# A change to a kernel

A Trainium2 kernel in raw Bass. Each change is traced through the code before it is run; then its result is given, and at the end why.

## The inputs

From the reference program:

~~~python
kernel_name = 'mk_sandwich_d1_jaxref_r8_2d8a92'
~~~

The reference program's inputs, by name, type and shape:

~~~text
L0_attn_x: float32 [2, 1024, 128]
L0_attn_w_in: float32 [384, 128]
L0_attn_kernel_offsets: float32 [16, 16]
L0_attn_kernel_amplitudes: float32 [16, 16]
L0_attn_kernel_sharpness: float32 [16, 16]
L0_ffn_ln1_w: float32 [128]
L0_ffn_ln1_b: float32 [128]
L0_ffn_w_qkv: float32 [128, 384]
L0_ffn_w_proj: float32 [128, 128]
L0_ffn_ln2_w: float32 [128]
L0_ffn_ln2_b: float32 [128]
L0_ffn_gate_w: float32 [128, 8]
L0_ffn_gate_b: float32 [8]
L0_ffn_w1: float32 [8, 128, 512]
L0_ffn_w2: float32 [8, 512, 128]
~~~

## The kernel

This version passes the check below. Parts that the changes do not touch are left out, as marked.

~~~python
import concourse.bass as bass
from concourse import mybir
from contextlib import ExitStack
import numpy as np
def sandwich_kernel(nc, x, w_in, offsets, amplitudes, sharpness, ln1_w, ln1_b, w_qkv, w_proj,
                    ln2_w, ln2_b, gate_w, gate_b, w1, w2, out):
    fp32, bf16 = mybir.dt.float32, mybir.dt.bfloat16
    ALU, ACT, AX = mybir.AluOpType, mybir.ActivationFunctionType, mybir.AxisListType
    B, L, D = x.shape
    P = 128
    T = B * L
    TT = T // P
    H = offsets.shape[0]
    NK = offsets.shape[1]
    DH = D // H
    SCALE = float(np.float32(1.0) / np.sqrt(np.float32(DH)))
    EPS = 1e-5
    E, _, HID = w1.shape
    HC = HID // P
    U = B * H
    QB = L // P
    N = 512
    G = T // N
    TG = N // P
    LEAST = -3.0e38
    PAIRS = H // 2
# ... lines 27 to 29 left out
    UB = 8
    TAW = 2 * L - P
    SKW = 2 * L - 32
    VM = 32
    NS = (T - E) // P + E
# ... lines 35 to 38 left out
    qp_dram = [nc.dram_tensor(f"q_parts{a}", (H, DH, 3, T), bf16, kind="Internal").ap() for a in range(2)]
    kp_dram = [nc.dram_tensor(f"k_parts{a}", (H, 3, DH, T), bf16, kind="Internal").ap() for a in range(2)]
    maxima_dram = nc.dram_tensor("maxima_rows", (2, 3 * QB, P), bf16, kind="Internal").ap()
    bias_dram = nc.dram_tensor("bias_rows", (H, 2 * L), fp32, kind="Internal").ap()
    bp_dram = nc.dram_tensor("bias_parts", (H, 3, 2 * L), bf16, kind="Internal").ap()
    with ExitStack() as ctx:
# ... lines 45 to 58 left out
        skew = feat[:, :].bitcast(bf16).rearrange("p (s c) -> p s c", s=2)
        no_use = [y_res[:, n * TG:(n + 1) * TG, :].rearrange("p t d -> p (t d)").bitcast(bf16) for n in range(2)]
        q_ring = [q_rows[:, 0], q_rows[:, 1], more_rows[:, 0, 0], more_rows[:, 0, 1]]
        k_ring = [k_rows[:, 0], k_rows[:, 1], more_rows[:, 1, 0], more_rows[:, 1, 1]]
        prob_mem = sb("prob_mem", [P, 2 * QB * L])
        prob = prob_mem[:, :].rearrange("p (s k q) -> p s k q", s=2, k=QB)
        bias_e = prob_mem[:, 0:4096].rearrange("p (t n) -> p t n", t=2)
        rel_pos = prob_mem[:, 4096:6144]
        bias_row = prob_mem[:, 6144:6144 + N]
        bias_rest = prob_mem[:, 6144 + N:6144 + 2 * N]
        bias_parts = prob_mem[:, 7168:7168 + 3 * N // 2].bitcast(bf16).rearrange("p (t n) -> p t n", t=3)
# ... lines 70 to 72 left out
        at = [0]
        def inside(n):
            at[0] += n
            return prob_mem[:, at[0] - n:at[0]]
# ... lines 77 to 82 left out
        assert at[0] <= 2 * QB * L
        v_ring = sb("v_ring", [P, 2, TT, VM])
        o_ring = sb("o_ring", [P, 2, L // 4])
# ... lines 86 to 95 left out
        amp_sel = sb("amp_sel", [P, 2, VM])
        ident = sb("ident", [P, P])
        ident_b = sb("ident_b", [P, P], bf16)
# ... lines 99 to 106 left out
        flip = sb("flip", [96, 32], bf16)
        unit_max = sb("unit_max", [P, 2, QB])
        max_rest = sb("max_rest", [P, 2, QB])
        max_parts = sb("max_parts", [P, 2, 3 * QB], bf16)
        max_rows = sb("max_rows", [3 * QB, 2, P], bf16)
# ... lines 112 to 114 left out
        before = sb("before", [P, P], bf16)
# ... lines 116 to 124 left out
        tiles_of = sb("tiles_of", [P, E, 1])
        pairs_ef = sb("pairs_ef", [P, E, E])
        first_tile = sb("first_tile", [P, E, 1])
        end_tile = sb("end_tile", [P, E, 1])
        place = sb("place", [P, TT, E])
        slot_f = sb("slot_f", [P, TT])
        at_least = sb("at_least", [P, TT, NS + 1])
        in_tile = sb("in_tile", [P, TT, NS])
        slot_tile = sb("slot_tile", [P, TT])
        place_in_tile = sb("place_in_tile", [P, TT])
        numbers = sb("numbers", [P, TT, 2, NS], bf16)
        slot_token = sb("slot_token", [P, NS])
        unused = sb("unused", [P, NS])
        gather_u = sb("gather_u", [P, NS], mybir.dt.uint32)
        ended = sb("ended", [P, NS, E])
        expert_f = sb("expert_f", [P, NS])
        expert_u = sb("expert_u", [P, NS], mybir.dt.uint32)
# ... lines 142 to 149 stand in the diff
        bias_loaded = sem("bias_loaded")
        w_in_loaded = sem("w_in_loaded")
        weights_loaded = sem("weights_loaded")
        moe_loaded = sem("moe_loaded")
        consts_ready = sem("consts_ready")
        pool_step = sem("pool_step")
        ident_ready = sem("ident_ready")
        mask_ready = sem("mask_ready")
        ones_ready = sem("ones_ready")
        flip_ready = sem("flip_ready")
        sharp_ready = sem("sharp_ready")
        amp_ready = sem("amp_ready")
        bias_sq = sem("bias_sq")
        bias_exp = sem("bias_exp")
        bias_mm = sem("bias_mm")
        bias_out = sem("bias_out")
        bias_stored = sem("bias_stored")
# ... lines 167 to 193 left out
        sa_done = [sem(f"sa{a}_done") for a in range(2)]
        max_done = [sem(f"max{a}_done") for a in range(2)]
        sb_done = [sem(f"sb{a}_done") for a in range(2)]
        exp_done = [sem(f"exp{a}_done") for a in range(2)]
        v_ready = [sem(f"v{a}_ready") for a in range(2)]
        av_done = [sem(f"av{a}_done") for a in range(2)]
        o_ready = [sem(f"o{a}_ready") for a in range(2)]
        unit_t_mm = [sem(f"unit{a}_t_mm") for a in range(2)]
        unit_recip = [sem(f"unit{a}_recip") for a in range(2)]
        unit_scaled = [sem(f"unit{a}_scaled") for a in range(2)]
        split_step = [sem(f"split{a}_step") for a in range(2)]
        max_t_mm = [sem(f"max{a}_t_mm") for a in range(2)]
        max_copied = [sem(f"max{a}_copied") for a in range(2)]
# ... lines 207 to 227 left out
        down_mm = sem("down_mm")
        y_ready = sem("y_ready")
        y_scattered = sem("y_scattered")
        y_loaded = [sem(f"y_loaded{g}") for g in range(G)]
        y_added = [sem(f"y_added_{e}") for e in ("dve", "pool")]
        out_ready = sem("out_ready")
        out_stored = sem("out_stored")
        past_wait_dve = sem("past_wait_dve")
        past_wait_pool = sem("past_wait_pool")
        ACT_TILES = (1, 2, 2, 1, 1, 2)
        def act_tiles_before(n):
            return G * sum(ACT_TILES[:n])
        def dve_tiles_before(n):
            return n * TT - act_tiles_before(n)
        def norm_group_out(eng, n, g):
            eng.wait_ge(ln_out_dve, dve_tiles_before(n) + (g + 1) * (TG - ACT_TILES[n]))
# ... lines 244 to 251 stand in the diff
        def _(sp):
            x_tiles = x.rearrange("b (t p) d -> p (b t) d", p=P)
            for g in range(G):
                sp.dma_start(x_res[:, g * TG:(g + 1) * TG, :], x_tiles[:, g * TG:(g + 1) * TG, :]).then_inc(x_loaded[g], 16)
                if g == 0:
                    for n, v in enumerate((offsets, amplitudes, sharpness)):
                        sp.dma_start(bias_par[:, n, :], v.rearrange("(t h) k -> (h k) t", t=2)).then_inc(bias_loaded, 16)
            sp.dma_start(w_in_nat[:], w_in.rearrange("(c p) d -> p c d", p=P)).then_inc(w_in_loaded, 16)
            sp.dma_start(w_qkv_sb[:], w_qkv.rearrange("d (c n) -> d c n", c=3)).then_inc(weights_loaded, 16)
            sp.dma_start(w_proj_sb[:], w_proj).then_inc(weights_loaded, 16)
            sp.dma_start(gate_w_sb[:], gate_w).then_inc(weights_loaded, 16)
            sp.dma_start(gate_b_sb[:], bass.AP(gate_b.tensor, gate_b.offset, [[0, P], [1, E]])).then_inc(weights_loaded, 16)
            for n, v in enumerate((ln1_w, ln1_b, ln2_w, ln2_b)):
                sp.dma_start(ln_par[:, n:n + 1], v.rearrange("(d o) -> d o", o=1)).then_inc(weights_loaded, 16)
            def store_bias():
                sp.wait_ge(bias_out, 1)
                for c in range(4):
                    sp.dma_start(bias_dram[:, c * N:(c + 1) * N], bias_row[VM * c:VM * c + H, :]).then_inc(bias_stored, 16)
            def store_parts(a, groups):
                for g in groups:
                    cols = slice(g * N, (g + 1) * N)
# ... lines 273 to 280 left out
                    if a == 0 and g == 1:
                        sp.wait_ge(bias_stored, 16 * 4)
                        for half in range(2):
                            table_of(0, 0, half)
                sp.wait_ge(parts_stored[a], 16 * 4 * (groups[-1] + 1))
            def rows_of(a, h, slot, loaded, which=(0, 1), lo=0, hi=T):
                for s in which:
                    ring = (q_ring, k_ring)[s][slot]
                    one = (qp_dram, kp_dram)[s][a][bass.ds(h, 1), 0, 0, lo:hi]
                    pairs = ([[0, 2], [T, 3 * DH]], [[T, 2 * DH], [0, 3]])[s]
                    last = (qp_dram[a][bass.ds(h, 1), :, 0, lo:hi], kp_dram[a][bass.ds(h, 1), 2, :, lo:hi])[s]
                    for f in range(2):
                        sp.dma_start(ring[f * HP:f * HP + 6 * DH, lo:hi],
                                     bass.AP(one.tensor, one.offset, pairs + [[1, hi - lo]])).then_inc(loaded, 16)
                        sp.dma_start(ring[f * HP + 6 * DH:f * HP + KR, lo:hi],
                                     last.rearrange("o d n -> (o d) n")).then_inc(loaded, 16)
            def first_rows(a):
                store_parts(a, range(G // 2))
                rows_of(a, 0, 0, first_loaded[a], lo=0, hi=L)
                store_parts(a, range(G // 2, G))
                rows_of(a, 0, 0, qk_loaded[a][0], lo=L, hi=T)
            def table_of(h, slot, half):
                row = bias_dram[bass.ds(h, 1), half * HP:half * HP + TAW]
                src = bass.AP(row.tensor, row.offset, [[1, HP], [1, TAW]])
                sp.dma_start(bias_tab[half * HP:(half + 1) * HP, slot, :], src).then_inc(tab_loaded[slot], 16)
            def skew_of(h, slot):
                row = bp_dram[bass.ds(h, 1), 0, 0:SKW]
                src = bass.AP(row.tensor, row.offset, [[2 * L, 3], [1, 32], [1, SKW]])
                sp.dma_start(skew[0:96, slot, 0:SKW], src).then_inc(skew_loaded[slot], 16)
# ... lines 310 to 316 left out
            for half in range(2):
                table_of(1, 1, half)
            sp.wait_ge(bias_split, 4)
            for c in range(4):
                sp.dma_start(bp_dram[:, :, c * N:(c + 1) * N], bias_parts[VM * c:VM * c + H]).then_inc(bias_parts_stored, 16)
# ... lines 322 to 325 left out
            def maxima_of(a, u, ul):
                sp.wait_ge(max_copied[a], u + 1)
                head_slot, b = (ul // B) % 4, ul % B
                sp.dma_start(maxima_dram[ul % 2], max_rows[:, ul % 2, :]).then_inc(mrow_stored[a], 16)
                sp.wait_ge(mrow_stored[a], 16 * (u + 1))
                maxima = maxima_dram[ul % 2].rearrange("(p q) c -> p (q c)", p=3)
                for f in range(2):
                    sp.dma_start(q_ring[head_slot][f * HP + KR:f * HP + KR + 3, b * L + f * N:b * L + (f + 1) * N],
                                 maxima[:, f * N:(f + 1) * N]).then_inc(mrow_loaded[a][ul % 2], 16)
            def stage(a):
# ... lines 336 to 338 left out
                def body(i, first=False, last=False):
                    for ul in range(UB):
                        u = UB * i + ul
                        hl = ul // B
                        if not (last and ul == UB - 1):
                            maxima_of(a, u + 1, ul + 1)
                        if not (first and ul < B):
                            if ul % B == 0:
                                sp.wait_ge(sb_done[a], 2 * QB * u)
                            if not (last and ul >= B):
                                rows_of(a, 4 * i + hl + 3, (hl + 3) % 4, qk_loaded[a][(hl + 3) % 4], which=(ul % B,))
                            if a == 0 and ul % B == 0 and not (last and ul >= UB - B):
                                skew_of(4 * i + hl + 1, (hl + 1) % 2)
                        if a == 0 and not (last and ul >= UB - 2 * B):
                            if ul % B == 0:
                                sp.wait_ge(max_done[0], QB * (u + B))
                            table_of(4 * i + hl + 2, hl % 2, ul % B)
# ... lines 356 to 358 left out
                with sp.Fori(1, U // UB - 1) as i:
                    body(i)
                body(U // UB - 1, last=True)
# ... lines 362 to 379 left out
        def _(pool):
            steps = [0]
            def chain(ins):
                steps[0] += 1
                ins.then_inc(pool_step, 1)
                pool.wait_ge(pool_step, steps[0])
            nc.gpsimd.iota(rel_pos, [[-1, 2 * L]], base=L - 1, channel_multiplier=0,
                           allow_small_or_imprecise_dtypes=True).then_inc(consts_ready, 1)
            chain(nc.gpsimd.memset(ident[:], 0.0))
            chain(nc.gpsimd.affine_select(out=ident[:], in_=ident[:], compare_op=ALU.not_equal, fill=1.0, base=0,
                                          pattern=[[-1, P]], channel_multiplier=1))
            nc.gpsimd.tensor_copy(ident_b[:], ident[:]).then_inc(ident_ready, 1)
            nc.gpsimd.memset(eps_col[:], EPS).then_inc(ident_ready, 1)
            chain(nc.gpsimd.memset(amp_sel[:], 1.0))
            chain(nc.gpsimd.affine_select(out=amp_sel[:], in_=amp_sel[:], compare_op=ALU.is_ge, fill=0.0, base=0,
                                          pattern=[[P, 2], [-NK, VM]], channel_multiplier=1))
            nc.gpsimd.affine_select(out=amp_sel[:], in_=amp_sel[:], compare_op=ALU.is_ge, fill=0.0,
                                    base=NK - 1, pattern=[[-P, 2], [NK, VM]], channel_multiplier=-1).then_inc(mask_ready, 1)
            pool.wait_ge(ident_ready, 2)
            pool.wait_ge(mask_ready, 1)
            for rows in (32, 96):
                chain(nc.gpsimd.memset(k_rows[rows:rows + 32], -1.0))
                chain(nc.gpsimd.memset(more_rows[rows:rows + 32, 1], -1.0))
            chain(nc.gpsimd.memset(v_ring[:], 0.0))
            chain(nc.gpsimd.memset(v_ring[:, :, :, DH:DH + 1], 1.0))
            pool.sem_inc(ones_ready, 1)
            chain(nc.gpsimd.memset(flip[:], 0.0))
            for n in range(3):
                chain(nc.gpsimd.affine_select(out=flip[:], in_=flip[:], compare_op=ALU.not_equal, fill=1.0,
# ... lines 409 to 426 left out
            def v_of(a, h, slot, wait):
                if wait:
                    pool.wait_ge(av_done[a], B * (h - 1))
                pool.sem_inc(past_wait_pool, 1)
                nc.gpsimd.tensor_copy(v_ring[:, slot, :, 0:DH],
# ... lines 432 to 440 left out
            def split_maxima(a, u, slot):
                pool.wait_ge(max_done[a], QB * (u + 1))
                m, r = unit_max[:, slot, :], max_rest[:, slot]
                hi, mid, lo = (max_parts[:, slot, n * QB:(n + 1) * QB] for n in range(3))
# ... lines 445 to 451 left out
            def stage(a):
                pool.wait_ge(v_evac[a], G)
                if a:
                    pool.wait_ge(av_done[0], U)
                split_maxima(a, 0, 0)
                split_maxima(a, 1, 1)
                def body(i, first=False, last=False):
                    for ul in range(UB):
                        if ul % 2 == 0:
                            v_of(a, 4 * i + ul // 2, (ul // 2) % 2, not (first and ul < 4))
                        if not (last and ul >= UB - AU):
                            split_maxima(a, UB * i + ul + AU, ul % 2)
                body(0, first=True)
                with pool.Fori(1, U // UB - 1) as i:
                    body(i)
                body(U // UB - 1, last=True)
            stage(0)
            def add_odd_groups(dst, wait, added):
                for g in range(1, G, 2):
                    ts = slice(g * TG, (g + 1) * TG)
                    wait(g)
# ... lines 473 to 495 left out
        def _(act):
# ... lines 497 to 504 left out
            def projections(a):
                for g in range(G):
                    cols = slice(g * N, (g + 1) * N)
                    act.wait_ge(q_mm[a], g + 1)
                    nc.scalar.activation(parts[:, 0, 0, cols], bank[:, 4 + 2 * (g % 2), :], ACT.Copy,
                                         scale=SCALE).then_inc(part_hi[a], 1)
                    act.wait_ge(k_mm[a], g + 1)
                    nc.scalar.copy(parts[:, 1, 0, cols], bank[:, 5 + 2 * (g % 2), :]).then_inc(part_hi[a], 1)
                    act.wait_ge(v_mm[a], g + 1)
                    nc.scalar.copy(v_nat[:, g * TG:(g + 1) * TG, :],
                                   bank[:, g, :].rearrange("p (t d) -> p t d", t=TG)).then_inc(v_evac[a], 1)
                    for s in range(2):
                        act.wait_ge(part_rest[a], 2 * g + s + 1)
                        nc.scalar.copy(parts[:, s, 1, cols], rest[:, g % 2, s, :]).then_inc(part_mid[a], 1)
            act.wait_ge(consts_ready, 1)
            act.wait_ge(bias_loaded, 48)
            for t in range(2):
                nc.scalar.activation(bias_e[:, t, :], rel_pos, ACT.Square, bias=bias_par[:, 0, t:t + 1]).then_inc(bias_sq, 1)
            act.wait_ge(ident_ready, 2)
            norm_part(0, x_res, norm)
            act.wait_ge(w_t_mm, 1)
            nc.scalar.copy(w_in_t[:].rearrange("p c d -> p (c d)"), bank[:, 4, 0:3 * D]).then_inc(w_t_ready, 1)
            act.wait_ge(sharp_ready, 2)
            for t in range(2):
                act.wait_ge(bias_sq, t + 1)
                nc.scalar.activation(bias_e[:, t, :], bias_e[:, t, :], ACT.Exp,
                                     scale=neg_sharp[:, t:t + 1]).then_inc(bias_exp, 1)
            def evacuate(a, u, slot, wait):
# ... lines 533 to 539 stand in the diff
                    for ul in range(UB):
                        u = UB * i + ul
                        if not (first and ul < 2):
                            act.wait_ge(av_done[a], u - 1)
                        for kb in range(QB):
                            if kb == 2 and not (first and ul < 1):
# ... lines 546 to 552 stand in the diff
                    body(i)
                evacuate(a, U - 1, (U - 1) % 2, True)
            stage(0)
            norm_part(1, norm, norm)
            norm_part(2, x_res, y_res)
            norm_part(3, y_res, norm)
            projections(1)
            stage(1)
            norm_part(4, y_res, norm)
            for g in range(G // 2):
                act.wait_ge(tp_done, 3 * G + g + 1)
                nc.scalar.activation(feat[:, g * N:(g + 1) * N], bank[:, g, :], ACT.Identity, scale=ln_par[:, 2:3],
                                     bias=ln_par[:, 3:4]).then_inc(feat_ready, 1)
            def four_tiles(i, first=False, tiles=4):
                for n in range(tiles):
                    j = 4 * i + n
                    act.wait_ge(up_mm, j + 1)
                    if not (first and n < 2):
                        act.wait_ge(down_mm, j - 1)
                    nc.scalar.activation(hidden[:, n % 2, :, :], bank[:, 2 + n % 2, :].rearrange("p (c n) -> p c n", c=HC),
# ... lines 573 to 579 left out
        def _(dve):
# ... lines 581 to 609 left out
            for t in range(2):
                ins = nc.vector.tensor_scalar(amp_sel[:, t, :], amp_sel[:, t, :], bias_par[:, 1, t:t + 1], None, ALU.mult)
            ins.then_inc(amp_ready, 1)
            def feature_major(a, par=None, groups=range(G), banks=G, ready=feat_ready):
                for g in groups:
                    dve.wait_ge(tp_done, a * G + g + 1)
                    dst, src = feat[:, g * N:(g + 1) * N], bank[:, g % banks, :]
# ... lines 617 to 619 left out
                        nc.vector.tensor_scalar(dst, src, ln_par[:, par:par + 1], ln_par[:, par + 1:par + 2],
                                                ALU.mult, ALU.add).then_inc(ready, 1)
            def projections(a):
                for g in range(G):
                    cols = slice(g * N, (g + 1) * N)
                    for s in range(2):
                        dve.wait_ge(part_hi[a], 2 * g + s + 1)
                        if g >= 2:
                            dve.wait_ge(part_lo[a], 2 * (g - 2) + s + 1)
                        nc.vector.scalar_tensor_tensor(rest[:, g % 2, s, :], bank[:, 4 + 2 * (g % 2) + s, :], SCALE if s == 0 else 1.0,
                                                       parts[:, s, 0, cols], ALU.mult, ALU.subtract).then_inc(part_rest[a], 1)
                    for s in range(2):
                        dve.wait_ge(part_mid[a], 2 * g + s + 1)
                        nc.vector.tensor_tensor(parts[:, s, 2, cols], rest[:, g % 2, s, :], parts[:, s, 1, cols],
                                                ALU.subtract).then_inc(part_lo[a], 1)
                    if a == 0 and g == 0:
                        dve.wait_ge(bias_mm, 1)
# ... lines 637 to 644 stand in the diff
                dve.wait_ge(unit_recip[a], u + 1)
                dve.sem_inc(past_wait_dve, 1)
# ... lines 647 to 655 stand in the diff
                    bias = bass.AP(tab.tensor, tab.offset, [list(tab.ap[0]), [-1, L]])
                    nc.vector.tensor_tensor_reduce(out=no_use[qb % 2], in0=scores, in1=bias, scale=1.0, scalar=LEAST, op0=ALU.add,
# ... lines 658 to 677 stand in the diff
                        done = last and ul >= UB - AU
                        if a == 0 and ul % B == 0 and not done:
# ... lines 680 to 690 stand in the diff
                body(U // UB - 1, last=True)
# ... lines 692 to 698 stand in the diff
                nc.vector.tensor_tensor(x_res[:, ts, :], x_res[:, ts, :], norm[:, ts, :], ALU.add).then_inc(x_added[0], 1)
            norm_apply(1, norm, norm, add_x, range(0, G, 2))
            norm_stats(2, x_res, lambda g: dve.wait_ge(x_added[g % 2], g // 2 + 1))
            norm_apply(2, x_res, y_res)
            norm_stats(3, y_res, lambda g: norm_group_out(dve, 2, g))
            norm_apply(3, y_res, norm)
            dve.wait_ge(weights_loaded, 16 * 8)
            feature_major(1, 0)
            projections(1)
            stage(1)
# ... lines 709 to 715 stand in the diff
                nc.vector.tensor_tensor(y_res[:, ts, :], y_res[:, ts, :],
                                        bank[:, 2 + g, :].rearrange("p (t d) -> p t d", t=TG), ALU.add).then_inc(proj_added, 1)
                dve.wait_ge(proj_added, g + 1)
            norm_stats(4, y_res, add_projection)
            norm_apply(4, y_res, norm)
            feature_major(3, 2, range(G // 2, G), ready=gate_feat_ready)
            n = [0]
            def chain(ins):
                n[0] += 1
                ins.then_inc(gate_step, 1)
                dve.wait_ge(gate_step, n[0])
            dve.wait_ge(moe_consts_ready, 1)
            dve.wait_ge(gate_mm, 1)
            gate_b_all = spread_ap(gate_b_sb[:, :], [0, TT], [1, E])
            order_all = spread_ap(order[:, :], [0, TT], [1, E])
            max_all = spread_ap(gate_max[:, :, :], [1, TT], [0, E])
            hot = onehot[:, 0:TT, :]
            chain(nc.vector.tensor_tensor(gate[:], bank[:, 7, 0:TT * E].rearrange("p (t e) -> p t e", t=TT), gate_b_all, ALU.add))
# ... lines 734 to 739 left out
            rank = bank[:, 6, 0:(TT + 1) * E].rearrange("p (t e) -> p t e", e=E)
# ... lines 741 to 761 left out
            chain(nc.vector.tensor_copy(slot_token[:], bank[:, 7, 0:NS]))
            chain(nc.vector.scalar_tensor_tensor(slot_token[:], bank[:, 7, NS:2 * NS], float(P), slot_token[:], ALU.mult, ALU.add))
# ... lines 764 to 781 left out
            def result(i, n):
# ... lines 783 to 785 left out
                nc.vector.tensor_copy(slot_y[:, bass.ds(j, 1), :].rearrange("p o d -> p (o d)"),
                                      bank[:, 4 + n % 2, 0:D]).then_inc(y_ready, 1)
            def features(i, n):
# ... lines 789 to 793 left out
                nc.vector.tensor_scalar(slot_feat[:, n, :], bank[:, n % 2, 0:P], ln_par[:, 2:3], ln_par[:, 3:4],
                                        ALU.mult, ALU.add).then_inc(slot_t_ready, 1)
            def four_tiles(i, first=False, last=False):
                for n in range(LAST if last else 4):
                    if not (last and n + 1 >= LAST):
                        features(i + (n + 1) // 4, (n + 1) % 4)
                    if not (last and n + 2 >= LAST):
# ... lines 801 to 803 left out
                    elif not first:
# ... lines 805 to 811 left out
            four_tiles(BODIES - 1, last=True)
# ... lines 813 to 824 left out
        def _(pe):
            pe.wait_ge(ident_ready, 1)
            pe.wait_ge(w_in_loaded, 16)
            for c in range(3):
                ins = nc.tensor.transpose(bank[:, 4, c * D:(c + 1) * D], w_in_nat[:, c, :], ident[:])
            ins.then_inc(w_t_mm, 1)
            def keep_warm(n):
                for _ in range(n):
                    nc.tensor.matmul(bank[:, 6, :], ident_b[:], spread_ap(ident_b[:, :], [0, N // P], [1, P]), start=True, stop=True)
            def transposes(a, src, wait):
                for g in range(G):
                    wait(g)
                    for tt in range(TG):
                        ins = nc.tensor.transpose(bank[:, g, tt * P:(tt + 1) * P], src[:, g * TG + tt, :], ident[:])
                    ins.then_inc(tp_done, 1)
            def bias_rows():
# ... lines 841 to 843 left out
                for t in range(2):
                    for c in range(4):
                        ins = nc.tensor.matmul(bank[VM * c:VM * (c + 1), 3, :], amp_sel[:, t, :],
                                               bias_e[:, t, c * N:(c + 1) * N],
                                               start=(t == 0), stop=(t == 1), tile_position=(0, VM * c))
                ins.then_inc(bias_mm, 1)
            def projections(a, wq, wk, wv):
                for g in range(G):
                    cols = slice(g * N, (g + 1) * N)
                    pe.wait_ge(feat_ready, a * G + g + 1)
                    if g >= 2:
                        pe.wait_ge(part_rest[a], 2 * g - 3)
                    nc.tensor.matmul(bank[:, 4 + 2 * (g % 2), :], wq, feat[:, cols], start=True, stop=True).then_inc(q_mm[a], 1)
                    if g >= 2:
                        pe.wait_ge(part_rest[a], 2 * g - 2)
                    nc.tensor.matmul(bank[:, 5 + 2 * (g % 2), :], wk, feat[:, cols], start=True, stop=True).then_inc(k_mm[a], 1)
                    if a == 0 and g == G - 1:
                        pe.wait_ge(bias_out, 1)
                    for tt in range(TG):
                        t = g * TG + tt
                        ins = nc.tensor.matmul(bank[:, g, tt * P:(tt + 1) * P], feat[:, t * P:(t + 1) * P], wv,
                                               start=True, stop=True)
                    ins.then_inc(v_mm[a], 1)
                    if a == 0 and g == 1:
                        bias_rows()
# ... lines 869 to 883 stand in the diff
                return nc.tensor.matmul(SA[slot][:, f, :], q_ring[head_slot][rows, b * L + qb * P:b * L + (qb + 1) * P],
                                        k_ring[head_slot][rows, b * L + f * N:b * L + (f + 1) * N], start=True, stop=True)
            def weigh_v(a, ul, kb, last_inc):
# ... lines 887 to 893 stand in the diff
                    ins.then_inc(av_done[a], 1)
            def before_av(a, i, ul, guard_bank):
                u = 4 * i + ul
# ... lines 897 to 963 stand in the diff
                            if kb < 2:
# ... lines 965 to 977 stand in the diff
                body(U // UB - 1, last=True)
            stage(0)
# ... lines 980 to 986 stand in the diff
            transposes(1, norm, lambda g: norm_group_out(pe, 3, g))
            pe.wait_ge(weights_loaded, 16 * 8)
            projections(1, w_qkv_sb[:, 0, :], w_qkv_sb[:, 1, :], w_qkv_sb[:, 2, :])
            pe.wait_ge(part_rest[1], 2 * G)
            pe.wait_ge(v_evac[1], G)
            stage(1)
            def output_transposes(groups):
                for g in groups:
                    for tt in range(TG):
                        ins = nc.tensor.transpose(bank[:, g % 2, tt * P:(tt + 1) * P], norm[:, g * TG + tt, :], ident[:])
                    ins.then_inc(tp_done, 1)
            def output_projection(groups):
                for g in groups:
                    pe.wait_ge(feat_ready, 2 * G + g + 1)
                    for tt in range(TG):
                        t = g * TG + tt
                        ins = nc.tensor.matmul(bank[:, 2 + g, tt * P:(tt + 1) * P], feat[:, t * P:(t + 1) * P], w_proj_sb[:],
                                               start=True, stop=True)
                    ins.then_inc(proj_mm, 1)
            pe.wait_ge(unit_scaled[1], U - 1)
            output_transposes(range(G // 2))
            pe.wait_ge(exp_done[1], 2 * QB * U)
# ... lines 1009 to 1015 stand in the diff
            pe.wait_ge(ln_stats, 5 * TT)
            keep_warm(WARM)
            transposes(3, norm, lambda g: norm_group_out(pe, 4, g))
            pe.wait_ge(proj_added, G)
            for t in range(TT):
                g = t // TG
                if g < G // 2:
                    pe.wait_ge(feat_ready, 3 * G + g + 1)
                else:
                    pe.wait_ge(gate_feat_ready, g - G // 2 + 1)
                ins = nc.tensor.matmul(bank[:, 7, t * E:(t + 1) * E], feat[:, t * P:(t + 1) * P], gate_w_sb[:], start=True, stop=True)
            ins.then_inc(gate_mm, 1)
            pe.wait_ge(gate_step, 6)
            out_tiles_e = bank[:, 6, 0:(TT + 1) * E]
            nc.tensor.matmul(out_tiles_e, before[:], onehot[:].rearrange("p t e -> p (t e)"), start=True, stop=False)
            for t in range(TT):
                ins = nc.tensor.matmul(out_tiles_e[:, (t + 1) * E:], ones_b[:], spread_ap(onehot[:, t, :], [0, TT - t], [1, E]),
                                       start=False, stop=(t == TT - 1))
            ins.then_inc(rank_mm, 1)
            pe.wait_ge(numbers_ready, 3)
            for t in range(TT):
                ins = nc.tensor.matmul(bank[:, 7, 0:2 * NS], has_place[:, t, :], numbers[:, t].rearrange("p a j -> p (a j)"),
                                       start=(t == 0), stop=(t == TT - 1))
            ins.then_inc(numbers_mm, 1)
            def sorted_rows(i, n):
# ... lines 1041 to 1044 left out
                nc.tensor.transpose(bank[:, n % 2, 0:P], slot_rows[:, n, :], ident[:]).then_inc(slot_t_mm, 1)
            def up(i, n, first):
# ... lines 1047 to 1051 left out
                for c in range(HC):
                    ins = nc.tensor.matmul(bank[:, 2 + n % 2, c * P:(c + 1) * P], w_ring[:, n, c * P:(c + 1) * P],
                                           slot_feat[:, n, :], start=True, stop=True)
                ins.then_inc(up_mm, 1)
            def down(i, n, first):
# ... lines 1057 to 1060 left out
                for c in range(HC):
                    ins = nc.tensor.matmul(bank[:, 4 + n % 2, 0:D], hidden[:, n % 2, c, :],
                                           w_ring[:, n, HID + c * D:HID + (c + 1) * D], start=(c == 0), stop=(c == HC - 1))
                ins.then_inc(down_mm, 1)
            def four_tiles(i, first=False, last=False):
                for n in range(LAST if last else 4):
                    if not (last and n + 1 >= LAST):
# ... lines 1068 to 1071 left out
                    elif not first:
# ... lines 1073 to 1077 left out
            four_tiles(BODIES - 1, last=True)
# ... lines 1079 to 1098 left out
~~~

## The check

Each version is built for the chip and then run in the instruction-level simulator with its race detector on. The run must end, and the outputs must be finite and agree with the reference within bounds. A version can fail by a data race, a semaphore race, a deadlock, NaN or inf, wrong values, a read of memory that it has not written, or a refusal by the build. The simulator fills memory that was never written with NaN and refuses most reads of bytes that still belong to an earlier tile. The race detector takes semaphore waits and drains, with what follows from them, as order. Queue order serves between TensorE's matmuls and transposes, except in the row-tile case below; on another engine it does not order a compute instruction's write after an earlier compute instruction's read, whatever the distance. It also counts as data races, when nothing orders them, two engines on one PSUM bank and 32-partition quadrant, reads included; two matmuls from different row tiles of one tiling mode into one bank and quadrant; and two Pool instructions in which different Q7 cores both read or both write the same 16 partitions, the cores being counted from each operand's start partition. A wait on an engine's compute instruction covers its earlier compute instructions. Most reads of SBUF or PSUM bytes last written under another tensor's name are refused, padding included.

## Change 1, to the kernel above

~~~diff
--- before.py
+++ after.py
@@ -142,8 +142,9 @@
         token_u = sb("token_u", [P, NS], mybir.dt.uint32)
         bank = ctx.enter_context(nc.psum_tensor("bank", [P, 8, N], fp32))
         SA = [bank[:, 0:2, :], bank[:, 2:4, :]]
-        SB = [bank[:, 4, :], bank[:, 5, :]]
-        AV = [bank[:, 6, :], bank[:, 7, :]]
+        SB = [bank[:, 4 + n, :] for n in range(3)]
+        AV = bank[:, 7, 0:L // 4]
+        LAST_OUT = bank[:, 4, 0:2 * P]
         def spread_ap(ap, *dims):
             return bass.AP(ap.tensor, ap.offset, [list(ap.ap[0])] + [list(d) for d in dims])
         x_loaded = [sem(f"x_loaded{g}") for g in range(G)]
@@ -244,8 +245,17 @@
             eng.wait_ge(ln_out_act, act_tiles_before(n) + (g + 1) * ACT_TILES[n])
         WARM = 12
         MAX_AT = 2
-        max_t = [bank[0:3 * QB, 6 + n, L // 4:L // 4 + P // 2].bitcast(bf16) for n in range(2)]
+        max_t = [SA[n][0:3 * QB, 1, 0:P // 2].bitcast(bf16) for n in range(2)]
         AU = 2
+        def sa_slot(ul, kb):
+            return (ul * (QB + 1) + kb + (kb > MAX_AT)) % 2
+        def out_slot(ul):
+            return (ul * (QB + 1) + MAX_AT + 1) % 2
+        HALVES = 2 * QB * UB
+        def sb_before(n):
+            if n >= 3:
+                return 3
+            return next(d for d in range(1, HALVES) if (HALVES + n - d) % HALVES % 3 == n and n - d < 0)
         ctx.enter_context(nc.allow_non_contiguous_dma(reason="head rows and skewed tables"))
         block = ctx.enter_context(nc.Block())
         @block.sync
@@ -533,7 +543,7 @@
                 act.wait_ge(av_done[a], u + 1)
                 if wait:
                     act.wait_ge(unit_t_mm[a], u - 1)
-                nc.scalar.copy(o_ring[:, slot, :], AV[slot][:, 0:L // 4]).then_inc(o_ready[a], 1)
+                nc.scalar.copy(o_ring[:, slot, :], AV).then_inc(o_ready[a], 1)
             projections(0)
             def stage(a):
                 def body(i, first=False):
@@ -546,7 +556,8 @@
                                 evacuate(a, u - 1, (ul - 1) % 2, not (first and ul < 3))
                             for half in range(2):
                                 act.wait_ge(sb_done[a], 2 * (QB * u + kb) + half + 1)
-                                nc.scalar.activation(prob[:, ul % 2, kb, half * N:(half + 1) * N], SB[half],
+                                nc.scalar.activation(prob[:, ul % 2, kb, half * N:(half + 1) * N],
+                                                     SB[(2 * (QB * ul + kb) + half) % 3],
                                                      ACT.Exp).then_inc(exp_done[a], 1)
                 body(0, first=True)
                 with act.Fori(1, U // UB) as i:
@@ -637,8 +648,8 @@
                         nc.vector.tensor_copy(bias_row, bank[:, 3, :]).then_inc(bias_out, 1)
             feature_major(0)
             projections(0)
-            def scale_unit(a, u, h, b, slot):
-                out_t = AV[slot][:, L // 4:L // 2].rearrange("p (s c m) -> p c s m", s=2, c=4)
+            def scale_unit(a, u, h, b, slot, out):
+                out_t = out.rearrange("p (s c m) -> p c s m", s=2, c=4)
                 dve.wait_ge(unit_t_mm[a], u + 1)
                 dve.sem_inc(past_wait_dve, 1)
                 nc.vector.reciprocal(recip[:, slot], out_t[:, :, :, DH]).then_inc(unit_recip[a], 1)
@@ -647,9 +658,9 @@
                 nc.vector.tensor_tensor(norm[:, b * QB:(b + 1) * QB, bass.ds(h * DH, DH)].rearrange("p (c s) j -> p c s j", s=2),
                                         out_t[:, :, :, 0:DH], spread_ap(recip[:, slot], [2, 4], [1, 2], [0, DH]),
                                         ALU.mult).then_inc(unit_scaled[a], 1)
-            def block_max(a, u, qb, slot, head_slot):
+            def block_max(a, u, qb, slot, head_slot, bank_slot):
                 dve.wait_ge(sa_done[a], QB * u + qb + 1)
-                scores = SA[qb % 2].rearrange("p a n -> p (a n)")
+                scores = SA[bank_slot].rearrange("p a n -> p (a n)")
                 if a == 0:
                     dve.sem_inc(past_wait_dve, 1)
                     tab = bias_tab[:, head_slot, qb * P + L - 1:qb * P + L]
@@ -658,20 +669,20 @@
                                                    op1=ALU.max, accum_out=unit_max[:, slot, qb:qb + 1]).then_inc(max_done[0], 1)
                 else:
                     nc.vector.tensor_reduce(unit_max[:, slot, qb:qb + 1], scores, AX.X, ALU.max).then_inc(max_done[1], 1)
-            def maxima_out(a, u, slot, stored):
+            def maxima_out(a, u, slot, bank_slot, stored):
                 dve.wait_ge(max_t_mm[a], u + 1)
                 if stored:
                     dve.wait_ge(mrow_stored[a], 16 * (u - 1))
-                nc.vector.tensor_copy(max_rows[:, slot, :], max_t[slot]).then_inc(max_copied[a], 1)
+                nc.vector.tensor_copy(max_rows[:, slot, :], max_t[bank_slot]).then_inc(max_copied[a], 1)
             def stage(a):
                 if a == 0:
                     dve.wait_ge(tab_loaded[0], 32)
                 for qb in range(QB):
-                    block_max(a, 0, qb, 0, 0)
+                    block_max(a, 0, qb, 0, 0, sa_slot(0, qb))
                 for qb in range(QB):
-                    block_max(a, 1, qb, 1, 0)
+                    block_max(a, 1, qb, 1, 0, sa_slot(1, qb))
                     if qb == MAX_AT:
-                        maxima_out(a, 0, 0, False)
+                        maxima_out(a, 0, 0, out_slot(1), False)
                 def body(i, first=False, last=False):
                     for ul in range(UB):
                         u, hl = UB * i + ul, (ul + AU) // B
@@ -680,11 +691,14 @@
                             dve.wait_ge(tab_loaded[hl % 2], 32 * (2 * i + hl // 2 + 1))
                         for qb in range(QB):
                             if not done:
-                                block_max(a, u + AU, qb, ul % 2, hl % 2)
-                            if qb == MAX_AT and not (last and ul == UB - 1):
-                                maxima_out(a, u + 1, (ul + 1) % 2, not (first and ul == 0))
-                        if not (first and ul == 0):
-                            scale_unit(a, u - 1, 4 * i + (ul + 1) // 2 - 1, (ul - 1) % 2, (ul - 1) % 2)
+                                block_max(a, u + AU, qb, ul % 2, hl % 2, sa_slot(ul, qb))
+                            if qb == MAX_AT:
+                                if not (last and ul == UB - 1):
+                                    maxima_out(a, u + 1, (ul + 1) % 2, out_slot(ul), not (first and ul == 0))
+                                if not (first and ul < 2):
+                                    scale_unit(a, u - 2, 4 * i + (ul - 2) // 2, ul % 2, ul % 2, SA[out_slot(ul)][:, 0, 0:2 * P])
+                    if last:
+                        scale_unit(a, U - 2, H - 1, 0, 0, SA[1 - out_slot(UB - 1)][:, 0, 0:2 * P])
                 body(0, first=True)
                 with dve.Fori(1, U // UB - 1) as i:
                     body(i)
@@ -692,7 +706,7 @@
             stage(0)
             def last_units(g):
                 if g == G // 2:
-                    scale_unit(0, U - 1, H - 1, 1, 1)
+                    scale_unit(0, U - 1, H - 1, 1, 1, LAST_OUT)
                 dve.wait_ge(unit_scaled[0], U - 1 if g < G // 2 else U)
             norm_stats(1, norm, last_units)
             def add_x(g, ts):
@@ -709,7 +723,7 @@
             feature_major(2, None, range(G // 2), 2)
             def add_projection(g):
                 if g == G // 2:
-                    scale_unit(1, U - 1, H - 1, B - 1, B - 1)
+                    scale_unit(1, U - 1, H - 1, 1, 1, LAST_OUT)
                     feature_major(2, None, range(G // 2, G), 2)
                 ts = slice(g * TG, (g + 1) * TG)
                 dve.wait_ge(proj_mm, g + 1)
@@ -869,15 +883,10 @@
             transposes(0, norm, lambda g: norm_group_out(pe, 0, g))
             pe.wait_ge(w_t_ready, 1)
             projections(0, w_in_t[:, 2, :], w_in_t[:, 0, :], w_in_t[:, 1, :])
-            def to_natural(a, u, slot, wait, maxima=False):
+            def to_natural(a, u, slot, out):
                 pe.wait_ge(o_ready[a], u + 1)
-                if wait:
-                    pe.wait_ge(unit_scaled[a], u - 1)
-                if maxima:
-                    pe.wait_ge(max_copied[a], u + 3)
                 for half in range(2):
-                    ins = nc.tensor.transpose(AV[slot][:, L // 4 + half * P:L // 4 + (half + 1) * P],
-                                              o_ring[:, slot, half * P:(half + 1) * P], ident[:])
+                    ins = nc.tensor.transpose(out[:, half * P:(half + 1) * P], o_ring[:, slot, half * P:(half + 1) * P], ident[:])
                 ins.then_inc(unit_t_mm[a], 1)
             def scores_a(slot, head_slot, b, qb, f):
                 rows = slice(f * HP, f * HP + KR)
@@ -887,7 +896,7 @@
                 head_slot, b = (ul // B) % 2, ul % B
                 W = L // 4
                 for c in range(4):
-                    ins = nc.tensor.matmul(AV[ul % 2][VM * c:VM * (c + 1), 0:W], v_ring[:, head_slot, b * QB + kb, :],
+                    ins = nc.tensor.matmul(AV[VM * c:VM * (c + 1), :], v_ring[:, head_slot, b * QB + kb, :],
                                            prob[:, ul % 2, kb, c * W:(c + 1) * W], start=(kb == 0), stop=(kb == QB - 1),
                                            tile_position=(0, VM * c))
                 if last_inc:
@@ -897,67 +906,80 @@
                 if ul % 2 == 0:
                     pe.wait_ge(v_ready[a], 2 * i + ul // 2 + 1)
                 if guard_bank:
-                    pe.wait_ge(unit_scaled[a], u - 1)
+                    pe.wait_ge(o_ready[a], u)
             pe.wait_ge(part_rest[0], 2 * G)
             pe.wait_ge(v_evac[0], G)
-            def block_a(a, u, ul, qb, guard, halves=(0, 1)):
+            def block_a(a, u, ul, qb, slot, guard, halves=(0, 1)):
                 if guard:
-                    pe.wait_ge(max_done[a], QB * u + qb - 1)
+                    pe.wait_ge(max_done[a], QB * u + qb - 1 + (qb == MAX_AT + 1))
                 for f in halves:
-                    ins = scores_a(qb % 2, (ul // B) % 4, ul % B, qb, f)
+                    ins = scores_a(slot, (ul // B) % 4, ul % B, qb, f)
                 return ins
-            def maxima_t(a, u, slot, guard):
+            def maxima_t(a, u, slot, bank_slot):
                 pe.wait_ge(split_step[a], 4 * u + 4)
-                if guard:
-                    pe.wait_ge(o_ready[a], u - 1)
-                nc.tensor.transpose(max_t[slot], max_parts[:, slot, :], ident_b[:]).then_inc(max_t_mm[a], 1)
+                nc.tensor.transpose(max_t[bank_slot], max_parts[:, slot, :], ident_b[:]).then_inc(max_t_mm[a], 1)
             def scores_b(a, u, ul, kb, f, guard):
                 rows = slice(f * HP, f * HP + KR + 3)
-                b = ul % B
+                b, n = ul % B, 2 * (QB * ul + kb) + f
                 if guard:
-                    pe.wait_ge(exp_done[a], 2 * (QB * u + kb) + f - 1)
-                return nc.tensor.matmul(SB[f], k_ring[ul // B][rows, b * L + kb * P:b * L + (kb + 1) * P],
+                    pe.wait_ge(exp_done[a], 2 * (QB * u + kb) + f + 1 - sb_before(n))
+                return nc.tensor.matmul(SB[n % 3], k_ring[ul // B][rows, b * L + kb * P:b * L + (kb + 1) * P],
                                         q_ring[ul // B][rows, b * L + f * N:b * L + (f + 1) * N],
                                         start=True, stop=(a == 1))
             def bias_b(ul, kb, f):
                 for c in range(4):
                     at = f * N - kb * P - 32 * c + L - 32
-                    ins = nc.tensor.matmul(SB[f][32 * c:32 * (c + 1), :], flip[:], skew[0:96, (ul // B) % 2, at:at + N],
+                    ins = nc.tensor.matmul(SB[(2 * (QB * ul + kb) + f) % 3][32 * c:32 * (c + 1), :], flip[:], skew[0:96, (ul // B) % 2, at:at + N],
                                            start=False, stop=True, tile_position=(0, 32 * c))
                 ins.then_inc(sb_done[0], 1)
             def stage(a):
                 for qb in range(QB):
                     if qb == 0:
                         pe.wait_ge(first_loaded[a], 16 * QK_DMAS)
-                    block_a(a, 0, 0, qb, qb >= 2).then_inc(sa_done[a], 1)
+                    block_a(a, 0, 0, qb, sa_slot(0, qb), qb >= 2).then_inc(sa_done[a], 1)
                 pe.wait_ge(qk_loaded[a][0], 16 * QK_DMAS)
                 for qb in range(QB):
-                    block_a(a, 1, 1, qb, True).then_inc(sa_done[a], 1)
+                    if qb == MAX_AT + 2:
+                        pe.wait_ge(max_copied[a], 1)
+                    block_a(a, 1, 1, qb, sa_slot(1, qb), True).then_inc(sa_done[a], 1)
                     if qb == MAX_AT:
-                        maxima_t(a, 0, 0, False)
+                        pe.wait_ge(max_done[a], QB + MAX_AT)
+                        maxima_t(a, 0, 0, out_slot(1))
                 if a == 0:
                     pe.wait_ge(flip_ready, 1)
                 def body(i, first=False, last=False):
                     for ul in range(UB):
                         u, lu = UB * i + ul, ul + AU
                         done = last and lu >= UB
+                        no_max, no_out = last and ul == UB - 1, first and ul < 2
                         pe.wait_ge(mrow_loaded[a][ul % 2], 32 * (4 * i + ul // 2 + 1))
                         if a == 0 and ul % B == 0:
                             pe.wait_ge(skew_loaded[(ul // B) % 2], 16 * (2 * i + ul // (2 * B) + 1))
                         for kb in range(QB):
-                            guard = not (first and ul == 0 and kb == 0)
                             if kb == 0 and lu % B == 0 and not done:
                                 pe.wait_ge(qk_loaded[a][(lu // B) % 4], 16 * QK_DMAS * (i + 1 + lu // UB))
                             for f in range(2):
-                                ins = scores_b(a, u, ul, kb, f, guard)
+                                ins = scores_b(a, u, ul, kb, f, not (first and ul == 0 and 2 * kb + f < 3))
                                 if a == 1:
                                     ins.then_inc(sb_done[1], 1)
                                 if not done:
-                                    ins = block_a(a, u + AU, lu, kb, f == 0, (1 - f,))
+                                    if f == 0 and kb == MAX_AT + 2:
+                                        if not no_max:
+                                            pe.wait_ge(max_copied[a], u + 2)
+                                        if not no_out:
+                                            pe.wait_ge(unit_scaled[a], u - 1)
+                                    ins = block_a(a, u + AU, lu, kb, sa_slot(ul, kb), f == 0, (1 - f,))
                             if not done:
                                 ins.then_inc(sa_done[a], 1)
-                            if kb == MAX_AT and not (last and ul == UB - 1):
-                                maxima_t(a, u + 1, (ul + 1) % 2, not (first and ul == 0))
+                            if kb == MAX_AT:
+                                if not done:
+                                    pe.wait_ge(max_done[a], QB * (u + AU) + MAX_AT)
+                                if not no_max:
+                                    maxima_t(a, u + 1, (ul + 1) % 2, out_slot(ul))
+                                if not no_out:
+                                    to_natural(a, u - 2, ul % 2, SA[out_slot(ul)][:, 0, 0:2 * P])
+                            if last and ul == UB - 1 and kb == QB - 2:
+                                to_natural(a, u - 1, (ul - 1) % 2, SA[1 - out_slot(ul)][:, 0, 0:2 * P])
                             if a == 0:
                                 for f in range(2):
                                     bias_b(ul, kb, f)
@@ -965,13 +987,12 @@
                                 if not (first and ul == 0):
                                     pe.wait_ge(exp_done[a], 2 * (QB * (u - 1) + kb + 6) + 2)
                                     weigh_v(a, (ul - 1) % UB, kb + 6, kb == 1)
-                            else:
-                                if kb == 2:
-                                    before_av(a, UB // 4 * i, ul, not (first and ul < 2))
+                            elif kb > 2:
+                                if kb == 3:
+                                    before_av(a, UB // 4 * i, ul, not (first and ul == 0))
                                 pe.wait_ge(exp_done[a], 2 * (QB * u + kb - 2) + 2)
-                                weigh_v(a, ul, kb - 2, False)
-                            if kb == 6 and not (first and ul == 0):
-                                to_natural(a, u - 1, (ul - 1) % 2, not (first and ul < 3), not (last and ul == UB - 1))
+                                for late in range(0 if kb == 3 else kb - 2, kb - 1):
+                                    weigh_v(a, ul, late, False)
                 body(0, first=True)
                 with pe.Fori(1, U // UB - 1) as i:
                     body(i)
@@ -980,7 +1001,7 @@
             pe.wait_ge(exp_done[0], 2 * QB * U)
             for kb in (6, 7):
                 weigh_v(0, 3, kb, kb == 7)
-            to_natural(0, U - 1, 1, True)
+            to_natural(0, U - 1, 1, LAST_OUT)
             pe.wait_ge(unit_scaled[0], U)
             norm_group_out(pe, 2, G - 1)
             keep_warm(WARM)
@@ -1009,7 +1030,7 @@
             for kb in (6, 7):
                 weigh_v(1, 3, kb, kb == 7)
             output_projection(range(G // 2))
-            to_natural(1, U - 1, (U - 1) % 2, True)
+            to_natural(1, U - 1, 1, LAST_OUT)
             pe.wait_ge(unit_scaled[1], U)
             output_transposes(range(G // 2, G))
             output_projection(range(G // 2, G))
~~~

### Trace

1. Hunks in order.
 - Allocation: `SB` becomes banks 4, 5, 6; `AV` becomes one buffer, bank 7 columns 0:256; `LAST_OUT` is bank 4 columns 0:256.
 - Helpers: `max_t` moves into the second bank of `SA[n]`; `sa_slot`, `out_slot`, `HALVES` and `sb_before` are new.
 - ACT: `evacuate` reads the single `AV`; `Exp` reads `SB[... % 3]`.
 - DVE: `scale_unit`, `block_max` and `maxima_out` take a bank slot; the scaling of a unit moves one unit later, with an extra call at the end of the last body.
 - DVE tails: units U-1 use `LAST_OUT`.
 - PE: `to_natural` loses its `unit_scaled` and `max_copied` waits; `before_av` waits `o_ready`; `block_a`, `maxima_t`, `scores_b` and `bias_b` use the new slots; the unit loop gets new waits; AV work starts at kb 3.
 - PE tails: `to_natural(..., LAST_OUT)`.

2. Sizes. `SA` has two banks of 512, so L=1024 and QB=8; B=2, T=2048, G=4. `HALVES = 2 * QB * UB` is 128. The tail's `weigh_v(0, 3, ...)` stands for ul=7: both give v slot 1 and prob slot 1. The head count H is not needed as a number.

3. Does the three-bank score ring have the right guard? Half m = 16u+2kb+f uses bank n%3 with n in 0..127. For n>=3 the predecessor is m-3, and the wait is `exp_done >= m+1-3`, which covers it. At the wrap, n=126 is on bank index 0, 127 on 1, 125 on 2. `sb_before(0)`: d=1 gives 127%3=1, d=2 gives 0, so 2. `sb_before(1)` is 2 and `sb_before(2)` is 5. All are exact. In the first body n<3 is unguarded, but `pe.wait_ge(part_rest[a], 2 * G)` precedes it and DVE's reads follow ACT's through `part_hi`. Closed. Row tiles f=0 and f=1 now take turns in one bank, with the `exp_done` wait between them.

4. Is the single `AV` overwritten before evacuation? Unit u-1 ends at kb 1 of unit u with `av_done`. ACT evacuates before its exp of kb 2. PE starts unit u at kb 3 after `pe.wait_ge(o_ready[a], u)`. At kb 3 the exp wait covers kb 0 and 1, and `range(0, 2)` weighs both; kb 7 weighs 5; 6 and 7 follow in the next unit. ACT's evacuation waits `av_done >= u` and `unit_t_mm >= u-2`; unit u-3 was transposed at kb 2 of unit u-1. No cycle appears.

5. Slots of the A scores. A unit takes nine turns: kb 0,1,2, the out turn, then kb 3..7. For unit 0 the slots are 0,1,0,(1),0,1,0,1,0. kb 3 reuses kb 2's slot, and the guard adds `(qb == MAX_AT + 1)`, giving `max_done >= 8u+3`. Unit 1 kb 0 is slot 1, last used by unit 0 kb 6; the guard 7 covers it. `out_slot(1)` is 0, last used by kb 1; `pe.wait_ge(max_done[a], QB + MAX_AT)` is 10 and covers it. kb 4 of unit 1 takes slot 0 again after `max_copied >= 1`. Closed for the prologue.

6. Steady trips. At kb 2 of unit u PE writes maxima into the second bank of `SA[out_slot(ul)]` and unit u-2's output into its first bank. Before kb 4's `block_a` takes that slot it waits `max_copied >= u+2` and `unit_scaled >= u-1`, which are exactly the DVE reads of maxima u+1 and output u-2. PE writing the first bank while DVE copies from the second uses different banks, so no bank conflict arises there. DVE's order is block_max 2, `maxima_out`, `scale_unit`, block_max 3; PE does not need block_max 3 before issuing the transposes. Closed. The head index `4 * i + (ul - 2) // 2` gives 4i-1 at ul=0, which is right.

7. The last body, where `done` holds at ul=6 and 7, drops both waits of step 6, since they stand under `if not done`. Are the out turns still guarded?
 - ul=6, u=U-2: `out_slot(6)` is 57%2 = 1. Slot 1 last held kb 7 of unit U-1 (45+8=53, odd). `maxima_t` for U-1 waits `split_step`, whose Pool code waited `max_done >= 8U`. So the write of unit U-4's output to bank 2 (`SA[1][:, 0, 0:2 * P]`) is ordered after the maxima.
 - ul=7, u=U-1, kb 2: `out_slot(7)` is 66%2 = 0. Unit U-3 goes to bank 0. The previous output there was unit U-5 at ul=5, whose scaling PE awaited at ul=5 kb 4. Ordered.

8. The added transpose: `if last and ul == UB - 1 and kb == QB - 2:` calls `to_natural(a, u - 1, (ul - 1) % 2, SA[1 - out_slot(ul)][:, 0, 0:2 * P])`. With ul=7 that is `SA[1][:, 0]`, bank 2, columns 0:256. Those are the same bytes that hold unit U-4's output from ul=6 kb 2. DVE reads them in `scale_unit(a, u - 2, ...)` at ul=6, first with `reciprocal`, then with `tensor_tensor`. What makes PE wait for those reads?

9. Candidates, one at a time.
 - `to_natural` itself waits only `o_ready >= U-1`. ACT's evacuation of U-2 waits `av_done >= U-1` and `unit_t_mm >= U-3`: the transposition of U-4, not its scaling.
 - The ul=7 wait on `mrow_loaded` follows, through SP, from `max_copied >= U`. DVE does `maxima_out` for U-1 at ul=6 just before `scale_unit` for U-4, so that covers scaling only through U-5.
 - `max_done` has no increments after unit U-1's blocks, all earlier on DVE than ul=6's scaling.
 - `exp_done` comes from ACT, which waits `sb_done`, `av_done` and `unit_t_mm`. `v_ready` comes from Pool, whose printed wait in `v_of` is on `av_done`.
 - `unit_scaled` at kb 4 is skipped at ul=6 and ul=7. The last one taken, at ul=5 with u=U-3, was `unit_scaled >= U-4`, which covers unit U-5. The next comes after the stage, too late.
 No chain reaches the DVE reads of unit U-4.

10. Could distance in time serve? PE writes bank 2 most of a unit later, so the values may well be right in a run, but the Trainium skill's PSUM page says the banks must be guarded by semaphores per bank and quadrant, and TensorE and VectorE run independently. The check orders only by waits. These accesses cover the same bytes on all four quadrants and have no order. Stage 0 already executes this path.

11. Remaining places. `LAST_OUT` in bank 4 follows `exp_done >= 2*QB*U`, so the last exp reads are over. Stage 1's output transposes into banks 0 and 1 wait `unit_scaled[1] >= U-1`. `keep_warm` writes bank 6 after `unit_scaled[0] >= U`. Operands are ordinary PSUM slices, and the transposes keep fp32 or bf16 as before. No build objection or deadlock is found.

12. Weighing: the rings, the single AV and the steady out turns all close. The drain at the end of stage 0 reuses bank 2 for unit U-2 with no wait on unit U-4's scaling, independent of any schedule. The forecast is a data race between PE's transpose write and DVE's reads of bank 2.

Verdict before the run: it fails with a data race (chance of passing: 7 in 100).

### Result

The version failed with a data race.

~~~text
PsumBankConflict: PSUM bank conflict (core 0): PE WRITE(bank) and the earlier DVE READ(bank) both use PSUM bank 2, partitions 0-31, and nothing orders them: the earlier instruction is DVE instruction #673 and engine PE is only synchronized with DVE instructions through #671.
Prior Instruction I-5504 : DVE TensorTensor out=[dt.float32@norm_set+112:[[2048, 128], [128, 8], [1, 8]]] in=[dt.float32@bank_set+1024:[[4096, 128], [32, 4], [128, 2], [1, 8]], dt.float32@recip_set:[[16, 128], [1, 8], [0, 8]]] op=AluOpType.mult  update:S[unit0_scaled]++1
Current Instruction I-12111 :  PE Matmult wait:S[o0_ready]>=31 out=[dt.float32@bank_set+1024:[[4096, 128], [1, 128]]] in=[dt.float32@ident_set:[[128, 128], [1, 128]], dt.float32@o_ring_set:[[512, 128], [1, 128]]] start_tensor_calc=True stop_tensor_calc=True is_transpose=True tile_size=(128, 128) tile_position=(0, 0) 
~~~

## Trying a fix

Steps 8 and 9 found this fault. `bank_set+1024` is bank 2; PE's transpose waits only `o0_ready` >= 31, which is U-1. DVE's #673, the read in `scale_unit` that increments `unit0_scaled`, lies beyond #671. PE needs a `unit_scaled` wait before the added `to_natural`.

~~~diff
--- before.py
+++ after.py
@@ -980,4 +980,5 @@
                                     to_natural(a, u - 2, ul % 2, SA[out_slot(ul)][:, 0, 0:2 * P])
                             if last and ul == UB - 1 and kb == QB - 2:
+                                pe.wait_ge(unit_scaled[a], u - 1)
                                 to_natural(a, u - 1, (ul - 1) % 2, SA[1 - out_slot(ul)][:, 0, 0:2 * P])
                             if a == 0:
~~~

Here u is U-1, so the wait counts U-2 scalings: unit U-4's reads of bank 2 and unit U-3's. Both units were transposed earlier by PE, and DVE scales U-3 with no need of later PE work, so no deadlock arises. The next increment, for U-2, needs the transpose behind the wait, so no semaphore race arises. The same wait orders the reuse of `recip` slot 0. A hidden second fault in stage 1 or the tails is the remaining risk. Chance of passing: 88 in 100.

The patched version passed the check.

The pass confirms that one wait before the added `to_natural` orders the accesses to bank 2; it does not show which count was needed, and the patched version was not run on a chip. The patch cures the fault with slightly more order than needed: unit U-4's scaling makes the count U-3, while `u - 1` also awaits unit U-3, whose output is in bank 0. That overlap is given up.

## Why change 1 failed

Two engines that use one PSUM bank and quadrant need a semaphore between them; the rule is that of the check and of the Trainium skill's PSUM page. Before the change `to_natural` itself waited on `unit_scaled`, in every call but the first two of a stage, whose slots held no earlier output, so each reuse of a slot was guarded wherever the call stood. A chip would be exposed too: the page says that the hardware does not arbitrate, and a write that came before the reads would also replace unread values.

The trace in hindsight. The forecast was right, and steps 8 and 9 decided it: they named the call, the bank and the unit, and showed that the `max_copied` chain covers scaling only through U-5. Step 10 is off in "most of a unit later": from the transpose of unit U-4 at ul 6, kb 2 to the added one at ul 7, kb 6 there are 12 kb steps in program order, one and a half units of 8. Its "The check orders only by waits" leaves out drains and the queue order between TensorE instructions; neither orders these two accesses. The other counts recompute: `sb_before` gives 2, 2 and 5; `out_slot` gives 1 at ul 6 and 0 at ul 7. The patched version, which differs by one wait, settles for the check the doubts closed on the rings, the single `AV` and the tails. The trace named no second fault.

To carry over. When a shared PSUM slot's release wait moves out of a helper and under a condition such as `if not done`, list every call of the helper in the last trips and find, for each, the wait that covers the slot's previous reader.
